# A change to a kernel

A Trainium2 kernel in Tile. Each change is traced through the code before it is run; then its result is given, and at the end why.

## The inputs

The reference program's inputs, by name, type and shape:

~~~text
x: float32 [3125, 256]
src: int32 [50000]
dst: int32 [50000]
edge_attr_64: float32 [50000, 64]
edge_weight: float32 [50000]
L0_gnn_W: float32 [256, 256]
L0_gnn_att_src: float32 [8, 32]
L0_gnn_att_dst: float32 [8, 32]
L0_gnn_bias: float32 [256]
L0_gnn_ln_w: float32 [256]
L0_gnn_ln_b: float32 [256]
L0_ffn_router_w: float32 [8, 256]
L0_ffn_w1: float32 [8, 256, 256]
L0_ffn_b1: float32 [8, 256]
L0_ffn_w2: float32 [8, 256, 256]
L0_ffn_b2: float32 [8, 256]
L1_gnn_W1: float32 [256, 576]
L1_gnn_b1: float32 [256]
L1_gnn_W2: float32 [256, 256]
L1_gnn_b2: float32 [256]
L1_gnn_W_ih: float32 [768, 256]
L1_gnn_b_ih: float32 [768]
L1_gnn_W_hh: float32 [768, 256]
L1_gnn_b_hh: float32 [768]
L1_ffn_router_w: float32 [32, 256]
L1_ffn_router_b: float32 [32]
L1_ffn_W1: float32 [32, 256, 64]
L1_ffn_b1: float32 [32, 64]
L1_ffn_W2: float32 [32, 64, 256]
L1_ffn_b2: float32 [32, 256]
L2_gnn_weight: float32 [256, 256]
L2_gnn_bias: float32 [256]
L2_ffn_Wr: float32 [256, 8]
L2_ffn_br: float32 [8]
L2_ffn_W1: float32 [8, 256, 256]
L2_ffn_b1: float32 [8, 256]
L2_ffn_g1: float32 [8, 256]
L2_ffn_be1: float32 [8, 256]
L2_ffn_m1: float32 [8, 256]
L2_ffn_v1: float32 [8, 256]
L2_ffn_W2: float32 [8, 256, 256]
L2_ffn_b2: float32 [8, 256]
L2_ffn_g2: float32 [8, 256]
L2_ffn_be2: float32 [8, 256]
L2_ffn_m2: float32 [8, 256]
L2_ffn_v2: float32 [8, 256]
L2_ffn_Wo: float32 [8, 256, 256]
L2_ffn_bo: float32 [8, 256]
L3_gnn_c1_w1: float32 [256, 256]
L3_gnn_c1_b1: float32 [256]
L3_gnn_c1_w2: float32 [256, 256]
L3_gnn_c1_b2: float32 [256]
L3_gnn_c1_g: float32 [256]
L3_gnn_c1_b: float32 [256]
L3_gnn_bn1_g: float32 [256]
L3_gnn_bn1_b: float32 [256]
L3_gnn_c2_w1: float32 [256, 256]
L3_gnn_c2_b1: float32 [256]
L3_gnn_c2_w2: float32 [256, 256]
L3_gnn_c2_b2: float32 [256]
L3_gnn_c2_g: float32 [256]
L3_gnn_c2_b: float32 [256]
L3_gnn_bn2_g: float32 [256]
L3_gnn_bn2_b: float32 [256]
L3_ffn_gate_w: float32 [256, 16]
L3_ffn_gate_b: float32 [16]
L3_ffn_w1: float32 [16, 256, 512]
L3_ffn_b1: float32 [16, 512]
L3_ffn_w2: float32 [16, 512, 256]
L3_ffn_b2: float32 [16, 256]
L3_ffn_gamma: float32 [256]
L3_ffn_beta: float32 [256]
~~~

## The kernel

This version passes the check below. Parts that the changes do not touch are left out, as marked.

~~~python
from contextlib import ExitStack, contextmanager, nullcontext
import concourse.bass as bass
import concourse.tile as tile
from concourse import bass_isa, mybir
from concourse._compat import with_exitstack
from concourse.masks import make_identity
F32 = mybir.dt.float32
BF16 = mybir.dt.bfloat16
I32 = mybir.dt.int32
U32 = mybir.dt.uint32
AF = mybir.ActivationFunctionType
OP = mybir.AluOpType
AX = mybir.AxisListType
PSUM = bass.MemoryType.PSUM
P = 128
N = 3125
D = 256
E = 50000
NT = 25
NR = NT * P
LAST = N - (NT - 1) * P
G = 8
NG = 49
NE = NG * G * P
ET = NG * G
K = 2
TR = NR + P
W = D + 8
HEADS = 8
BLOCKS = [(s, min(512, NR - s)) for s in range(0, NR, 512)]
# ... lines 31 to 33 left out
GF = 14
def tiles(k, n, T):
    return (k * N - n) // T + n
SLOTS = max(T * tiles(k, n, T) for k, n, T in ((2, 8, 256), (1, 32, 128), (2, 16, 256)))
# ... lines 38 to 40 left out
W_FIRST = [max(0, int(_edge(t, -1) // P)) for t in range(NT)]
W_LAST = [min(ET - 1, int(-(-_edge(t + 1, 1) // P)) - 1) for t in range(NT)]
W_LAST[NT - 1] = ET - 1
WIN = [[t for t in range(NT) if W_FIRST[t] <= i <= W_LAST[t]] for i in range(ET)]
BT = 18
# ... lines 46 to 51 left out
B_FULL = [int(_count(t, -1) // P) for t in range(NT)]
RUNS = []
for _i in range(ET):
    if RUNS and WIN[_i] == RUNS[-1][2]:
        RUNS[-1][1] = _i + 1
    else:
        RUNS.append([_i, _i + 1, WIN[_i]])
# ... lines 59 to 61 left out
def gnn_ffn_kernel(ctx: ExitStack, tc: tile.TileContext, I: dict, out: bass.AP):
    nc = tc.nc
    V, S, PE = nc.vector, nc.scalar, nc.tensor
# ... lines 65 to 74 stand in the diff
    iota32 = const.tile([P, 32], F32, name="iota32")
    nc.gpsimd.iota(iota32, pattern=[[1, 32]], base=0, channel_multiplier=0,
                   allow_small_or_imprecise_dtypes=True)
    ones1 = const.tile([1, P], F32, name="ones1")
    V.memset(ones1, 1.0)
    zero = const.tile([P, W], F32, name="zero")
    V.memset(zero, 0.0)
    x = const.tile([P, NT, D], F32, name="x")
# ... lines 83 to 96 stand in the diff
    nc.gpsimd.iota(iota256, pattern=[[1, 2 * P]], base=0, channel_multiplier=0,
                   allow_small_or_imprecise_dtypes=True)
    node_id = const.tile([P, NT], F32, name="node_id")
    nc.gpsimd.iota(node_id, pattern=[[P, NT]], base=0, channel_multiplier=1,
                   allow_small_or_imprecise_dtypes=True)
    iota1 = const.tile([P, P], F32, name="iota1")
    nc.gpsimd.iota(iota1, pattern=[[1, P]], base=1, channel_multiplier=0, allow_small_or_imprecise_dtypes=True)
    valid = const.tile([P, NT], F32, name="valid")
    V.tensor_scalar(valid, node_id, N - 0.5, None, op0=OP.is_lt)
    upper = const.tile([P, P], F32, name="upper")
    V.memset(upper, 1.0)
    nc.gpsimd.affine_select(out=upper, in_=upper, compare_op=OP.is_gt, fill=0.0, base=0,
# ... lines 109 to 116 stand in the diff
    sloc = const.tile([P, ET], F32, name="sloc")
# ... lines 118 to 123 stand in the diff
        V.tensor_tensor(dloc, colf["dst"], dloc, op=OP.subtract)
        V.tensor_tensor(wid, dloc, wid, op=OP.is_lt)
        V.scalar_tensor_tensor(wid, dloc, 0.0, wid, op0=OP.is_ge, op1=OP.mult)
        ok = p.tile([P, 1], F32, name="win_ok")
        V.tensor_reduce(ok, wid, AX.X, OP.min)
        col1 = p.tile([P, 1], F32, name="win_1")
        V.memset(col1, 1.0)
        pt = ps.tile([1, 1], F32, name="win_p")
        PE.matmul(pt, ok, col1, start=True, stop=True)
        okf = p.tile([1, 1], F32, name="win_f")
        V.tensor_scalar(okf, pt, P - 0.5, None, op0=OP.is_gt)
        V.tensor_scalar(stile, colf["src"], 1.0 / P, -(P - 1.0) / (2.0 * P), op0=OP.mult, op1=OP.add)
        V.tensor_scalar(stile, stile, 1.5 * 2.0 ** 23, 1.5 * 2.0 ** 23, op0=OP.add, op1=OP.subtract)
        nc.gpsimd.iota(wid, pattern=[[P, ET]], base=0, channel_multiplier=1, allow_small_or_imprecise_dtypes=True)
        V.tensor_scalar(wid, wid, E - 0.5, float(NT), op0=OP.is_ge, op1=OP.mult)
        V.tensor_tensor(stile, stile, wid, op=OP.max)
        V.scalar_tensor_tensor(sloc, stile, -float(P), colf["src"], op0=OP.mult, op1=OP.add)
        V.tensor_scalar(sloc, sloc, 1.0, None, op0=OP.add)
        rt = p.tile([P, NT + 1], F32, name="win_rt")
# ... lines 143 to 146 left out
        po, pc = (ps.tile([P, NT + 1], F32, name="win_p" + k) for k in "oc")
        PE.matmul(pc, ones, rt, start=True, stop=True)
        PE.matmul(po, upper, rt, start=True, stop=True)
        V.scalar_tensor_tensor(sadj, iota256[:, :NT + 1], float(BT * P), po, op0=OP.mult, op1=OP.add)
        V.tensor_scalar(sadj, sadj, -1.0, None, op0=OP.add)
        lo, hi = p.tile([1, NT], F32, name="win_lo"), p.tile([1, NT], F32, name="win_hi")
        for a, b in ((0, NT - 1), (NT - 1, NT)):
            V.tensor_scalar(hi[:, a:b], pc[0:1, a:b], B_TILES[a] * P + 0.5, None, op0=OP.is_lt)
            V.tensor_scalar(lo[:, a:b], pc[0:1, a:b], B_FULL[a] * P - 0.5, None, op0=OP.is_gt)
        V.tensor_tensor(lo, lo, hi, op=OP.mult)
        V.tensor_reduce(hi[:, 0:1], lo, AX.X, OP.min)
# ... lines 158 to 166 stand in the diff
            row = (b * BT + B_FULL[b]) * P
            nc.sync.dma_start(slot_r[row:row + n * P].rearrange("(k p) w -> p k w", p=P),
                              zero[:, :D + 1].unsqueeze(1).to_broadcast([P, n, D + 1]))
    def tables(name, width):
        tabs = [tc.dram_tile([TR, width], F32, name=f"{name}{i}") for i in range(K)]
        for t in tabs:
            nc.sync.dma_start(t.rearrange("(p a) w -> p a w", p=P),
                              zero[:, :width].unsqueeze(1).to_broadcast([P, TR // P, width]))
# ... lines 175 to 183 left out
        V.tensor_tensor(r, r, v, op=OP.mult)
        V.tensor_tensor(r, r, s, op=OP.add)
        V.tensor_scalar(o, r, 0.5, None, op0=OP.mult)
    def rsqrt(pool, o, v, eps, tag):
        t = pool.tile(list(v.shape), F32, name=tag + "_e")
        V.tensor_scalar(t, v, eps, None, op0=OP.add)
        root(pool, t, t, tag)
        V.reciprocal(o, t)
    def norm_tiles(p, src, dst, t0, n):
        st = p.tile([P, n, 6], F32, name="ln_st")
        mv = p.tile([P, n, 2], F32, name="ln_mv")
        rs = p.tile([P, n], F32, name="ln_rs")
        for t in range(n):
            V.bn_stats(st[:, t], src[:, t0 + t])
            V.bn_aggr(mv[:, t], st[:, t])
        rsqrt(p, rs, mv[:, :, 1], EPS, "ln")
        for t in range(n):
            V.tensor_scalar(dst[:, t0 + t], src[:, t0 + t], mv[:, t, 0:1], rs[:, t:t + 1],
                            op0=OP.subtract, op1=OP.mult)
    def layernorm(src, dst):
        with tc.tile_pool(name="ln", bufs=1) as p:
            norm_tiles(p, src, dst, 0, NT)
    def transpose_nodes(src, dst):
        with tc.tile_pool(name="tps", bufs=3, space=PSUM) as ps:
            for s, n in BLOCKS:
                for c in range(2):
                    pt = ps.tile([P, 512], F32, name="tp")
# ... lines 211 to 215 left out
    def transposed(src):
        nonlocal xnT
        with tc.tile_pool(name="xt", bufs=1) as p:
            xnT = p.tile([P, 2, NR], F32, name="xnT")
            transpose_nodes(src, xnT)
            yield
    def load_w(pool, name, rows=2, cols=D):
        t = pool.tile([P, rows, cols], F32, name="w_" + name)
        nc.scalar.dma_start(t, I[name].rearrange("(k p) c -> p k c", p=P))
        return t
    def load_t(pool, name):
        t = pool.tile(list(I[name].shape), F32, name="a_" + name)
# ... lines 228 to 230 left out
        t = pool.tile([P, n], F32, name="b_" + name)
        nc.scalar.dma_start(t, bc_rows(I[name], n))
        return t
# ... lines 234 to 239 stand in the diff
            for g in range(NG):
                gs = slice(g * G, (g + 1) * G)
                row = p.tile([P, G, P], I32, name="e_row")
                kr = I[key + "_row"]
                nc.sync.dma_start(row.rearrange("p t j -> p (t j)"),
# ... lines 245 to 284 left out
    def window_sums(width, messages, scaled, consume):
        with tc.tile_pool(name="wedge", bufs=2) as p, \
                tc.tile_pool(name="wedge_eq", bufs=6) as pe, \
                tc.tile_pool(name="wedge_acc", bufs=3, space=PSUM) as pacc, \
                tc.tile_pool(name="wedge_ps", bufs=3, space=PSUM) as ps:
# ... lines 290 to 309 left out
    def split3(pool, o, v):
        shape = list(v.shape)
        r = pool.tile(shape, F32, name="sp_r")
        V.tensor_copy(o[:, :, 0], v)
        V.tensor_tensor(r, v, o[:, :, 0], op=OP.subtract)
        V.tensor_copy(o[:, :, 1], r)
        V.tensor_tensor(r, r, o[:, :, 1], op=OP.subtract)
        V.tensor_copy(o[:, :, 2], r)
    def dst_hot(pool, g, bufs=None):
        row = pool.tile([P, GF * P], I32, name="w_row", bufs=1)
        kr = I["dst_row"]
        nc.sync.dma_start(row, bass.AP(tensor=kr.tensor, offset=kr.offset + g * GF * P,
                                       ap=[[0, P], [1, GF * P]]))
        hot = {}
# ... lines 324 to 326 left out
            hot[t] = pool.tile([P, GF * P], BF16, name=f"w_hot{k}", **({"bufs": bufs} if bufs else {}))
# ... lines 328 to 330 left out
    def from_dst(o, hot, i, parts, width, start=True):
# ... lines 332 to 336 left out
    def logits(pool, wname, n, bname=None):
# ... lines 338 to 340 left out
        per = min(NT, 512 // n)
        with tc.tile_pool(name="lg_ps", bufs=2, space=PSUM) as ps:
            for t0 in range(0, NT, per):
# ... lines 344 to 349 left out
                pv = pt[:, :m * n].rearrange("p (t e) -> p t e", e=n)
# ... lines 351 to 363 left out
        hot = []
# ... lines 365 to 371 left out
        hot, mx = best(pool, lg, n, 2)
# ... lines 373 to 376 left out
        V.tensor_scalar(w0, r, 1.0, None, op0=OP.add)
        V.reciprocal(w0, w0)
        V.tensor_tensor(r, r, w0, op=OP.mult)
        c, d = (pool.tile([P, NT, n], F32, name="t2" + k) for k in "cd")
        V.tensor_tensor(c, hot[0], w0.unsqueeze(2).to_broadcast([P, NT, n]), op=OP.mult)
        V.tensor_tensor(d, hot[1], r.unsqueeze(2).to_broadcast([P, NT, n]), op=OP.mult)
        V.tensor_tensor(c, c, d, op=OP.add)
        return hot, (w0, r), c
    def transpose_small(pool, src, n, name):
        dst = pool.tile([n, NR], F32, name=name)
        with tc.tile_pool(name="ts_ps", bufs=2, space=PSUM) as ps:
            for s, m in BLOCKS:
                pt = ps.tile([n, 512], F32, name="ts_p")
                for u in range(m // P):
# ... lines 391 to 404 stand in the diff
                tc.tile_pool(name="ex_py", bufs=3, space=PSUM) as ppy:
            for e in range(n):
                ws = []
                for i, (name, f, _) in enumerate(layers):
                    w = wp.tile([P, 2, f], F32, name=f"ex_w{i}")
# ... lines 410 to 412 left out
                wl = wp.tile([P, nf, D], F32, name="ex_wl")
# ... lines 414 to 436 left out
    def slots(pool, hot, n, T):
        m = tiles(len(hot), n, T)
        h = pool.tile([P, n, NT], F32, name="sl_h")
        hv = h.rearrange("p e t -> p t e")
        vb = valid.unsqueeze(2).to_broadcast([P, NT, n])
        if len(hot) == 1:
            V.tensor_tensor(hv, hot[0], vb, op=OP.mult)
        else:
            V.tensor_tensor(hv, hot[0], hot[1], op=OP.add)
            V.tensor_tensor(hv, hv, vb, op=OP.mult)
# ... lines 447 to 459 stand in the diff
        V.tensor_tensor_scan(end, zero[:, 0:1].to_broadcast([P, n]), cnt, 0.0, OP.add, OP.add)
        V.tensor_tensor(adj, adj, cum[:, :, NT - 1], op=OP.subtract)
# ... lines 462 to 474 stand in the diff
            V.tensor_tensor(h.rearrange("p e t -> p t e"), o, cum.rearrange("p e t -> p t e"), op=OP.mult)
            f = pool.tile([P, NT], F32, name=f"sl_f{k}")
            V.tensor_reduce(f, h.rearrange("p e t -> p t e"), AX.X, OP.add)
            V.scalar_tensor_tensor(f, f, node_id[:, 0:1], valid, op0=OP.subtract, op1=OP.mult)
# ... lines 479 to 485 stand in the diff
        groups.append(key)
        def put(idx, rows):
            d = nc.gpsimd.indirect_dma_start(out=table, in_=rows, in_offset=None,
                                             out_offset=bass.IndirectOffsetOnAxis(ap=idx, axis=0)).ins
            if len(names) == count - 1:
                for name in names[:-1]:
                    tc.add_manual_dep(d, name, mybir.DependencyInfo(mybir.DependencyClass.Sync,
                                                                    mybir.DependencyReason.DATA), reason="the last")
            elif names:
                tc.declare_no_dep(d, group=key, reason="rows of their own")
# ... lines 496 to 510 stand in the diff
                    tc.tile_pool(name="se_ph", bufs=4, space=PSUM) as pph, \
                    tc.tile_pool(name="se_py", bufs=2, space=PSUM) as ppy:
                last = None
                def load(i):
                    nonlocal last
                    with tc.issue_after(last.ins) if last else nullcontext():
                        e = nc.values_load(eid[0:1, i:i + 1], engines=[mybir.EngineType.SP],
# ... lines 518 to 524 stand in the diff
                        for u in range(nu):
# ... lines 526 to 535 stand in the diff
                    for j in range(nj):
                        ph = pph.tile([P, T], F32, name="se_ph")
                        for c in range(2):
                            PE.matmul(ph[:fp], w[:, c * f + j * P:c * f + j * P + fp], xT[:, c],
                                      start=c == 0, stop=c == 1)
                        S.activation(h[:fp, j], ph[:fp], act, bias=w[:fp, o1 + j:o1 + j + 1])
                    if i + 1 < m:
                        nxt = load(i + 1)
                    py = ppy.tile([P, nu, D], F32, name="se_py")
                    kp = P if f >= P else f + 1
                    for u in range(nu):
# ... lines 547 to 549 left out
                    y = hp.tile([P, nu, D], F32, name="se_y")
                    if f < P:
                        V.tensor_scalar(y, py, 0.0, None, op0=OP.max)
                    else:
# ... lines 554 to 566 stand in the diff
        exs = p.tile([P, NT, 8], F32, name="exs")
        w = load_w(p, "L0_gnn_W")
        with transposed(xn), tc.tile_pool(name="gat_ps", bufs=3, space=PSUM) as ps, \
                tc.tile_pool(name="gat_t", bufs=2) as tp:
            att = {k: load_bc(tp, "L0_gnn_" + k, D) for k in ("att_src", "att_dst")}
            for t in range(NT):
                pt = ps.tile([P, D], F32, name="gat_p")
                for c in range(2):
                    PE.matmul(pt, xnT[:, c, t * P:(t + 1) * P], w[:, c], start=c == 0, stop=c == 1)
                S.copy(hs[:, t, :D], pt)
            for t0 in range(0, NT, 5):
                ts = slice(t0, t0 + 5)
# ... lines 579 to 598 left out
    def gat():
# ... lines 600 to 602 left out
        with tc.tile_pool(name="gat", bufs=1) as p:
# ... lines 604 to 620 left out
            with tc.tile_pool(name="gat_o", bufs=2) as op_:
# ... lines 622 to 624 left out
                def normalise(t0, n, s):
                    ts = slice(t0, t0 + n)
# ... lines 627 to 643 left out
                for t0 in range(0, NT, 5):
                    ts = slice(t0, t0 + 5)
                    b3 = [P, 5, D]
# ... lines 647 to 649 left out
    def add_two(acc, w):
        def add(t, g):
            for k in range(2):
                V.scalar_tensor_tensor(acc[:, t], g[:, k], w[k][:, t:t + 1], acc[:, t], op0=OP.mult, op1=OP.add)
        return add
    def moe_gelu():
        layernorm(x, xn)
        with tc.tile_pool(name="m0", bufs=1) as p:
            with transposed(xn):
                lg = logits(p, "L0_ffn_router_wT", 8)
            hot, w, c = top2(p, lg, 8)
# ... lines 661 to 667 stand in the diff
        whh = load_w(p, "L1_gnn_W_hhT", 2, 3 * D)
        bih = load_t(p, "L1_gnn_b_ih_col")
        bhh = load_t(p, "L1_gnn_b_hh_col")
        bsum = p.tile([P, 6], F32, name="bsum")
        V.tensor_tensor(bsum, bih, bhh, op=OP.add)
# ... lines 673 to 728 left out
    def block_transposed(pool, ps, src, t0, nt, name):
        o = pool.tile([P, 2, 512], F32, name=name)
        for c in range(2):
            pt = ps.tile([P, 512], F32, name="bt_p")
            for u in range(nt):
                PE.transpose(pt[:, u * P:(u + 1) * P], src[:, t0 + u, c * P:(c + 1) * P], ident)
            S.copy(o[:, c, :nt * P], pt[:, :nt * P])
        return o
    class Router:
        def __init__(self, p, n, count, wname, bname=None, bias=None):
# ... lines 739 to 744 left out
        def block(self, sp, bp, ps, t0, nt, acc=None):
            n, ts = self.n, slice(t0, t0 + nt)
            norm_tiles(sp, x, xn, t0, nt)
            xT = block_transposed(bp, ps, xn, t0, nt, "ro_xT")
            pt = ps.tile([P, 512], F32, name="bt_p")
# ... lines 750 to 754 left out
            pv = pt[:, :nt * n].rearrange("p (t e) -> p t e", e=n)
# ... lines 756 to 766 left out
            b3 = [P, nt, n]
# ... lines 768 to 782 left out
            pt = ps.tile([P, 512], F32, name="bt_p")
# ... lines 784 to 786 left out
            S.copy(cT[:, :nt * P], pt[:n, :nt * P])
            for t in range(0, nt, 2):
                m = min(2, nt - t)
                pt = ps.tile([P, 512], F32, name="bt_p")
                for v in range(m):
                    PE.matmul(pt[:, v * D:(v + 1) * D], cT[:, (t + v) * P:(t + v + 1) * P], self.bias,
# ... lines 793 to 801 stand in the diff
                zero_slots()
                zero_buckets(slot_r)
                a_parts = p.tile([P, NT, 3, 16], BF16, name="gw_ap")
                with tc.tile_pool(name="gw_s", bufs=1) as tp:
                    split3(tp, a_parts, ad)
                with tc.tile_pool(name="gw_e", bufs=2) as ep, tc.tile_pool(name="gw_eq", bufs=6) as eqp, \
                        tc.tile_pool(name="gw_b", bufs=2) as bp, tc.tile_pool(name="gw_t", bufs=1) as sp, \
                        tc.tile_pool(name="gw_acc", bufs=3, space=PSUM) as pacc, \
                        tc.tile_pool(name="gw_pa", bufs=2, space=PSUM) as ppa, \
                        tc.tile_pool(name="gw_bt", bufs=3, space=PSUM) as pbt:
# ... lines 812 to 814 left out
                    acc = {}
                    def consume(t, s):
                        b3 = [P, HEADS, D // HEADS]
# ... lines 818 to 825 left out
                        if t % 4 == 3 or t == NT - 1:
                            t0 = t - t % 4
                            nt = t + 1 - t0
                            ts = slice(t0, t + 1)
                            norm_tiles(sp, xn, xn, t0, nt)
                            b3 = [P, nt, D]
# ... lines 832 to 836 left out
                    for g in range(ET // GF):
# ... lines 838 to 844 left out
                        pv = pa[:, :GF * 16].rearrange("p (u k) -> p u k", k=16)
# ... lines 846 to 857 left out
                        for u in range(GF):
# ... lines 859 to 862 left out
                            for k, t in enumerate(WIN[i]):
                                if i == W_FIRST[t]:
                                    acc[t] = pacc.tile([P, 512], F32, name="gw_acc")
                                    own = bp.tile([P, W], F32, name="gw_own")
                                    V.tensor_tensor(own[:, :D].rearrange("p (h c) -> p h c", h=HEADS),
# ... lines 868 to 870 left out
                                    V.tensor_copy(own[:, D:], exs[:, t])
                                    PE.matmul(acc[t][:, :W], ident, own, start=True, stop=False)
                                PE.matmul(acc[t][:, :W], eq[:, k * P:(k + 1) * P], m[:, u],
# ... lines 874 to 880 stand in the diff
        p_tab = tc.dram_tile([NR, D], F32, name="mp_p")
        q_tab = tc.dram_tile([NR, D], F32, name="mp_q")
        with transposed(xn), tc.tile_pool(name="mp", bufs=1) as p:
            w1 = {k: load_w(p, "L1_gnn_W1T_" + k) for k in "ab"}
            w1c = load_t(p, "L1_gnn_W1T_c")
            b1 = load_bc(p, "L1_gnn_b1", D)
            with tc.tile_pool(name="mp_ps", bufs=4, space=PSUM) as ps, tc.tile_pool(name="mp_t", bufs=3) as tp:
                for t0 in range(0, NT, 5):
                    o = {k: tp.tile([P, 5, D], F32, name="mp_o" + k) for k in "ab"}
# ... lines 890 to 921 left out
            with tc.tile_pool(name="gru", bufs=2) as q, \
                    tc.tile_pool(name="gru_ps", bufs=3, space=PSUM) as ps, \
                    tc.tile_pool(name="gru_pt", bufs=2, space=PSUM) as pst:
                for s, n in BLOCKS:
                    block(q, ps, pst, s, n, load_sums(q, tabs, W, s // P, n // P), xnT[:, :, s:s + n])
    def bucket_slots(p, pos):
        acc = p.tile([P, ET], F32, name="bk_pos")
        for b in range(NT + 1):
            eq, cum = (p.tile([P, ET], F32, name="bk_" + k, bufs=2) for k in ("eq", "cum"))
            V.tensor_scalar(eq, stile, float(b), None, op0=OP.is_equal)
            V.tensor_tensor_scan(cum, zero[:, 0:1].to_broadcast([P, ET]), eq, sadj[:, b:b + 1], OP.add, OP.add)
            V.tensor_tensor(cum if b else acc, cum, eq, op=OP.mult)
            if b:
                V.tensor_tensor(acc, acc, cum, op=OP.add)
# ... lines 936 to 961 stand in the diff
                    r = ep.tile([P, GF, D + 1], F32, name="mq_r", bufs=3)
                    V.tensor_copy(r[:, :, D], sloc[:, g * GF:(g + 1) * GF])
                    for u in range(0, GF, 2):
                        pt = ps.tile([P, 2, D], F32, name="mq_pe")
                        for v in range(2):
                            i = g * GF + u + v
                            PE.matmul(pt[:, v], ea[:, (u + v) * P:(u + v + 1) * P], w1c, start=True, stop=False)
                            from_dst(pt[:, v], hot, i, q_parts, D, start=False)
                        S.copy(r[:, u:u + 2, :D], pt)
# ... lines 971 to 973 left out
        with tc.tile_pool(name="mb", bufs=1) as p, tc.tile_pool(name="mb_e", bufs=2) as ep, \
                tc.tile_pool(name="mb_b", bufs=2) as bp, tc.tile_pool(name="mb_g", bufs=1) as gp, \
                tc.tile_pool(name="mb_acc", bufs=2, space=PSUM) as pacc, \
# ... lines 977 to 983 left out
            for s, n in BLOCKS:
# ... lines 985 to 991 left out
                for u in range(n // P):
# ... lines 993 to 1000 left out
                    acc = pacc.tile([P, 512], F32, name="mb_acc")
                    for k0 in range(0, B_TILES[b], GB):
                        m = min(GB, B_TILES[b] - k0)
                        r = ep.tile([P, GB, D + 1], F32, name="mb_r", bufs=3)
                        row = (b * BT + k0) * P
# ... lines 1006 to 1018 left out
                        for h0 in range(0, m, 2):
# ... lines 1020 to 1025 left out
                            S.activation(f[:, h0:h1, :D], f[:, h0:h1, :D], AF.Relu)
                        for k in range(m):
                            PE.matmul(acc[:, :W], eq[:, k], f[:, k], start=k0 + k == 0, stop=k0 + k == B_TILES[b] - 1)
                    S.copy(seg[:, u], acc[:, :W])
                block(gp, gps, gpt, s, n, seg, hT)
    def moe_top1():
        layernorm(x, xn)
        with tc.tile_pool(name="m1", bufs=1) as p:
# ... lines 1034 to 1041 stand in the diff
        V.tensor_tensor(sq, v, v, op=OP.mult)
        V.tensor_scalar(a, sq, 1 / 13, 1 / 11, op0=OP.mult, op1=OP.add)
        for k in (9, 7, 5, 3, 1):
            V.tensor_tensor(a, a, sq, op=OP.mult)
            V.tensor_scalar(a, a, 1 / k, None, op0=OP.add)
        V.tensor_tensor(a, a, v, op=OP.mult)
        V.tensor_scalar(b, v, -1.0, 1.0, op0=OP.mult, op1=OP.add)
        V.reciprocal(b, b)
        V.scalar_tensor_tensor(b, v, 1.0, b, op0=OP.add, op1=OP.mult)
        S.activation(b, b, AF.Ln)
        V.scalar_tensor_tensor(b, b, 0.5, a, op0=OP.mult, op1=OP.subtract)
        V.tensor_scalar(sq, v, 0.25, None, op0=OP.is_ge)
        V.tensor_tensor(b, b, sq, op=OP.mult)
        V.tensor_tensor(o, a, b, op=OP.add)
# ... lines 1056 to 1059 left out
    def hyper():
# ... lines 1061 to 1067 left out
        with tc.tile_pool(name="hy_x", bufs=1) as px:
# ... lines 1069 to 1112 left out
            with tc.tile_pool(name="hy", bufs=1) as p:
# ... lines 1114 to 1162 left out
                with transposed(u), tc.tile_pool(name="hy_ps", bufs=3, space=PSUM) as ps:
# ... lines 1164 to 1221 left out
        with transposed(xn), tc.tile_pool(name="m2", bufs=1) as p:
# ... lines 1223 to 1248 left out
    def hyper_bn(h_tab):
        layernorm(x, xn)
        x_tab = tc.dram_tile([NR, D + 1], F32, name="hy_x")
        with ExitStack() as st:
            def pool(name, bufs, space=None):
                return st.enter_context(tc.tile_pool(name=name, bufs=bufs, space=space) if space
# ... lines 1255 to 1630 left out
    def hconvs(windowed, h_tab1=None):
# ... lines 1632 to 1634 left out
        with tc.tile_pool(name="hc", bufs=1) as p:
            hT = p.tile([P, 2, NR], F32, name="hc_hT")
            def conv(c, inT):
# ... lines 1638 to 1642 left out
                if not ready:
# ... lines 1644 to 1646 left out
                    with ExitStack() as st:
# ... lines 1648 to 1650 left out
                        ps = st.enter_context(tc.tile_pool(name="hc_ps", bufs=4, space=PSUM))
# ... lines 1652 to 1674 left out
                with tc.tile_pool(name="hc_a", bufs=2) as q, \
                        tc.tile_pool(name="hc_pt", bufs=1 if windowed else 3, space=PSUM) as pst, \
                        tc.tile_pool(name="hc_pa", bufs=1 if windowed else 3, space=PSUM) as ps:
# ... lines 1678 to 1726 left out
            with tc.tile_pool(name="hc_f", bufs=3, space=PSUM) as ps, tc.tile_pool(name="hc_ft", bufs=2) as tp:
                for t in range(NT):
# ... lines 1729 to 1731 left out
                    r = tp.tile([P, D], F32, name="hc_fr")
                    V.tensor_tensor(r, xn[:, t], pt, op=OP.add)
                    V.scalar_tensor_tensor(x[:, t], r, 0.0, x[:, t], op0=OP.max, op1=OP.add)
    def moe_relu():
        layernorm(x, xn)
        with tc.tile_pool(name="m3", bufs=1) as p:
            gamma = load_bc(p, "L3_ffn_gamma", D)
            beta = load_bc(p, "L3_ffn_beta", D)
# ... lines 1740 to 1766 stand in the diff
        hconvs(True, h_tab)
        moe_relu()
# ... lines 1769 to 1774 stand in the diff
        mpnn()
        moe_top1()
        hyper()
# ... lines 1778 to 1785 stand in the diff
        return np.ascontiguousarray(a)
    i = {k: np.asarray(v) for k, v in inputs.items()}
    o = {"x": c(i["x"])}
    for k in ("src", "dst"):
        v = np.concatenate([i[k], np.full(NE - E, N, i[k].dtype)])
        o[k + "_row"] = v
        o[k + "_col"] = c(v.reshape(ET, P).T)
    v = np.concatenate([i["edge_weight"], np.zeros(NE - E, i["edge_weight"].dtype)])
    o["ew_col"] = c(v.reshape(ET, P).T)
# ... lines 1795 to 1809 left out
    def lanes(w1, b1, w2, b2=None):
        n, _, f = w1.shape
# ... lines 1812 to 1842 left out
~~~

## The check

Each version is built for the chip and then run in the instruction-level simulator with its race detector on. The run must end, and the outputs must be finite and agree with the reference within bounds. A version can fail by a data race, a semaphore race, a deadlock, NaN or inf, wrong values, a read of memory that it has not written, or a refusal by the build. The simulator fills memory that was never written with NaN and refuses most reads of bytes that still belong to an earlier tile. Tile gives a tile its slot at its first write; tiles of one tag take their slots in the order in which the code first writes them, while other ready work may be reordered; a deadlock over slots is found when the kernel is built.

## Change 1, to the kernel above

~~~diff
--- before.py
+++ after.py
@@ -65,10 +65,6 @@
     const = ctx.enter_context(tc.tile_pool(name="const", bufs=1))
     ident = const.tile([P, P], F32, name="ident")
     make_identity(nc, ident)
-    lower = const.tile([P, P], F32, name="lower")
-    V.memset(lower, 1.0)
-    nc.gpsimd.affine_select(out=lower, in_=lower, compare_op=OP.is_gt, fill=0.0, base=0,
-                            pattern=[[-1, P]], channel_multiplier=1)
     spare = const.tile([P, 1], F32, name="spare")
     nc.gpsimd.iota(spare, pattern=[[0, 1]], base=NR, channel_multiplier=1,
                    allow_small_or_imprecise_dtypes=True)
@@ -83,14 +79,13 @@
     V.memset(x[:, NT - 1], 0.0)
     nc.sync.dma_start(x[:, :NT - 1], I["x"][:(NT - 1) * P].rearrange("(t p) d -> p t d", p=P))
     nc.sync.dma_start(x[:LAST, NT - 1], I["x"][(NT - 1) * P:])
-    xn = const.tile([P, NT, D], F32, name="xn")
+    xw = const.tile([P, NT, D + 1], F32, name="xn")
+    xn = xw[:, :, :D]
     xnT = None
     col, colf, lead = {}, {}, {}
     for k in ("src", "dst"):
         col[k] = const.tile([P, ET], I32, name=k + "_col")
         nc.scalar.dma_start(col[k], I[k + "_col"])
-        colf[k] = const.tile([P, ET], F32, name=k + "_colf")
-        V.tensor_copy(colf[k], col[k])
     ew = const.tile([P, ET], F32, name="ew")
     nc.scalar.dma_start(ew, I["ew_col"])
     iota256 = const.tile([P, 2 * P], F32, name="iota256")
@@ -109,8 +104,8 @@
                             pattern=[[1, P]], channel_multiplier=-1)
     ones = const.tile([P, P], F32, name="ones")
     V.memset(ones, 1.0)
-    slot_x = tc.dram_tile([SLOTS + P, D], F32, name="slot_x")
-    slot_y = tc.dram_tile([SLOTS + P, D], F32, name="slot_y")
+    slot_x = tc.dram_tile([SLOTS + P, D + 1], F32, name="slot_x")
+    rows_y = tc.dram_tile([2 * NR + P, D], F32, name="rows_y")
     dloc = const.tile([P, ET], F32, name="dloc")
     flag = const.tile([1, 1], I32, name="flag")
     stile = const.tile([P, ET], F32, name="stile")
@@ -118,6 +113,9 @@
     sadj = const.tile([P, NT + 1], F32, name="sadj")
     with tc.tile_pool(name="win", bufs=1) as p, tc.tile_pool(name="win_ps", bufs=1, space=PSUM) as ps:
         wid = p.tile([P, ET], F32, name="win_w")
+        for k in ("src", "dst"):
+            colf[k] = p.tile([P, ET], F32, name=k + "_colw")
+            V.tensor_copy(colf[k], col[k])
         for a, b, ts in RUNS:
             nc.gpsimd.memset(dloc[:, a:b], float(ts[0] * P))
             nc.gpsimd.memset(wid[:, a:b], float(len(ts) * P))
@@ -158,9 +156,10 @@
         V.tensor_tensor(okf, okf, hi[:, 0:1], op=OP.mult)
         V.tensor_copy(flag, okf)
     def zero_slots():
-        for tab, n in ((slot_x, SLOTS + P), (slot_y, P)):
-            nc.sync.dma_start(tab[:n].rearrange("(a p) w -> p a w", p=P),
-                              zero[:, :D].unsqueeze(1).to_broadcast([P, n // P, D]))
+        nc.sync.dma_start(slot_x.rearrange("(a p) w -> p a w", p=P),
+                          zero[:, :D + 1].unsqueeze(1).to_broadcast([P, SLOTS // P + 1, D + 1]))
+        for k in range(2):
+            nc.sync.dma_start(rows_y[P + k * NR + N:P + (k + 1) * NR], zero[:NR - N, :D])
     def zero_buckets(slot_r):
         for b in range(NT):
             n = B_TILES[b] - B_FULL[b]
@@ -234,6 +233,7 @@
     def gather(dst, table, idx):
         nc.gpsimd.indirect_dma_start(out=dst, out_offset=None, in_=table,
                                      in_offset=bass.IndirectOffsetOnAxis(ap=idx, axis=0))
+    lower = None
     def edge_sums(key, tabs, width, messages, scaled, first):
         with tc.tile_pool(name="edge", bufs=2) as p, \
                 tc.tile_pool(name="edge_ps", bufs=6, space=PSUM) as ps:
@@ -391,14 +391,15 @@
                     PE.transpose(pt[:, u * P:(u + 1) * P], src[:, s // P + u], ident)
                 V.tensor_copy(dst[:, s:s + m], pt[:, :m])
         return dst
-    def add_expert_bias(pool, c, n, bname, acc):
+    def add_expert_bias(pool, c, n, bname, acc, o=None):
+        o = acc if o is None else o
         cT = transpose_small(pool, c, n, "cT")
         b = load_t(pool, bname)
         with tc.tile_pool(name="eb_ps", bufs=2, space=PSUM) as ps:
             for t in range(NT):
                 pt = ps.tile([P, D], F32, name="eb_p")
                 PE.matmul(pt, cT[:, t * P:(t + 1) * P], b, start=True, stop=True)
-                V.tensor_tensor(acc[:, t], acc[:, t], pt, op=OP.add)
+                V.tensor_tensor(o[:, t], acc[:, t], pt, op=OP.add)
     def experts(pool, n, layers, last, c, acc):
         with tc.tile_pool(name="ex_w", bufs=2) as wp, tc.tile_pool(name="ex_h", bufs=2) as hp, \
                 tc.tile_pool(name="ex_ph", bufs=4, space=PSUM) as pph, \
@@ -447,13 +448,14 @@
         cum = pool.tile([P, n, NT], F32, name="sl_c")
         V.tensor_tensor_scan(cum.rearrange("p e t -> p (e t)"), zero[:, 0:1].to_broadcast([P, n * NT]),
                              h.rearrange("p e t -> p (e t)"), 0.0, OP.add, OP.add)
-        rt, adj, cnt = (pool.tile([P, n], F32, name="sl_" + k) for k in ("rt", "adj", "cnt"))
+        rt, adj, cnt, total = (pool.tile([P, n], F32, name="sl_" + k) for k in ("rt", "adj", "cnt", "tot"))
         V.tensor_reduce(rt, h, AX.X, OP.add)
         with tc.tile_pool(name="sl_ps", bufs=1, space=PSUM) as ps:
             po, pc = ps.tile([P, n], F32, name="sl_po"), ps.tile([P, n], F32, name="sl_pc")
             PE.matmul(pc, ones, rt, start=True, stop=True)
             PE.matmul(po, upper, rt, start=True, stop=True)
-            V.tensor_scalar(cnt, pc, 1.0 / T, (T - 1) / (2.0 * T), op0=OP.mult, op1=OP.add)
+            V.tensor_copy(total, pc)
+            V.tensor_scalar(cnt, total, 1.0 / T, (T - 1) / (2.0 * T), op0=OP.mult, op1=OP.add)
             V.tensor_scalar(cnt, cnt, 2.0 ** 23, 2.0 ** 23, op0=OP.add, op1=OP.subtract)
             V.tensor_tensor(adj, po, rt, op=OP.add)
         end = pool.tile([P, n], F32, name="sl_e")
@@ -462,13 +464,13 @@
         V.tensor_tensor(cnt, end, cnt, op=OP.subtract)
         V.scalar_tensor_tensor(adj, cnt, float(T), adj, op0=OP.mult, op1=OP.add)
         V.tensor_scalar(adj, adj, P - 1.0, None, op0=OP.add)
-        le = pool.tile([1, m, n], F32, name="sl_le")
-        V.tensor_tensor(le, end[0:1].unsqueeze(1).to_broadcast([1, m, n]),
-                        iota256[0:1, :m].unsqueeze(2).to_broadcast([1, m, n]), op=OP.is_le)
-        ef = pool.tile([1, m], F32, name="sl_ef")
+        le = pool.tile([P, m, n], F32, name="sl_le")
+        V.tensor_tensor(le, cnt.unsqueeze(1).to_broadcast([P, m, n]),
+                        iota256[:, :m].unsqueeze(2).to_broadcast([P, m, n]), op=OP.is_le)
+        ef = pool.tile([P, m], F32, name="sl_ef")
         V.tensor_reduce(ef, le, AX.X, OP.add)
         eid = pool.tile([1, m], I32, name="sl_eid")
-        V.tensor_scalar(eid, ef, n - 1.0, None, op0=OP.min)
+        V.tensor_scalar(eid, ef[0:1], -1.0, None, op0=OP.add)
         V.tensor_tensor(cum, cum, adj.unsqueeze(2).to_broadcast([P, n, NT]), op=OP.add)
         pos = []
         for k, o in enumerate(hot):
@@ -479,7 +481,17 @@
             i = pool.tile([P, NT], I32, name=f"sl_i{k}")
             V.tensor_scalar(i, f, node_id[:, 0:1], None, op0=OP.add)
             pos.append(i)
-        return pos, eid
+        V.scalar_tensor_tensor(adj, cnt, float(T), total, op0=OP.mult, op1=OP.add)
+        V.tensor_copy(end[:, 0:1], adj[:, 0:1])
+        V.tensor_tensor(end[:, 1:], adj[:, 1:], adj[:, :n - 1], op=OP.subtract)
+        V.tensor_tensor(le, le, end.unsqueeze(1).to_broadcast([P, m, n]), op=OP.mult)
+        V.tensor_reduce(ef, le, AX.X, OP.add)
+        V.scalar_tensor_tensor(ef, iota256[:, :m], -float(T), ef, op0=OP.mult, op1=OP.add)
+        lim = pool.tile([P, m, T // P], F32, name="sl_lim")
+        for u in range(T // P):
+            V.tensor_scalar(lim[:, :, u], ef, -float(u * P), node_id[:, 0:1], op0=OP.add, op1=OP.is_gt)
+            V.tensor_scalar(lim[:, :, u], lim[:, :, u], 2.0 ** 20, node_id[:, 0:1], op0=OP.mult, op1=OP.add)
+        return pos, eid, lim
     groups = []
     def scatter(table, count):
         names, key = [], f"scatter{len(groups)}"
@@ -496,15 +508,21 @@
             tc.add_to_no_dep_group(key, d)
             names.append(d.name)
         return put
-    def sparse_experts(hot, n, T, name, f, act, add, beside=iter(())):
+    def sparse_experts(hot, n, T, name, f, act, beside=iter(()), meanwhile=None):
         m, nu, nj, fp = tiles(len(hot), n, T), T // P, -(-f // P), min(f, P)
         o1, o2 = 2 * f, 2 * f + nj
         with tc.tile_pool(name="se", bufs=1) as p:
-            pos, eid = slots(p, hot, n, T)
+            V.tensor_scalar(xw[:, :, D], node_id, float(P), None, op0=OP.add)
+            pos, eid, lim = slots(p, hot, n, T)
             put = scatter(slot_x[:P + m * T], len(hot) * NT)
             for k in range(len(hot)):
                 for t in range(NT):
-                    put(pos[k][:, t:t + 1], xn[:, t])
+                    if k:
+                        V.tensor_scalar(xw[:, t, D:], xw[:, t, D:], float(NR), None, op0=OP.add)
+                    put(pos[k][:, t:t + 1], xw[:, t])
+            back = scatter(rows_y, m * nu)
+            if meanwhile:
+                meanwhile()
             with tc.tile_pool(name="se_w", bufs=4) as wp, tc.tile_pool(name="se_x", bufs=3) as xp, \
                     tc.tile_pool(name="se_h", bufs=3) as hp, \
                     tc.tile_pool(name="se_pt", bufs=2, space=PSUM) as ppt, \
@@ -518,7 +536,7 @@
                                            min_val=0, max_val=n - 1)
                     w = wp.tile([P, o2 + nj * D], F32, name="se_w")
                     last = nc.sync.dma_start(w, I[name][bass.ds(e * P, P)])
-                    r = xp.tile([P, nu, D], F32, name="se_r")
+                    r = xp.tile([P, nu, D + 1], F32, name="se_r")
                     nc.sync.dma_start(r, slot_x[P + i * T:P + (i + 1) * T].rearrange("(u p) d -> p u d", p=P))
                     pt = ppt.tile([P, 2, T], F32, name="se_pt")
                     for c in range(2):
@@ -526,10 +544,12 @@
                             PE.transpose(pt[:, c, u * P:(u + 1) * P], r[:, u, c * P:(c + 1) * P], ident)
                     xT = xp.tile([P, 2, T], F32, name="se_xT")
                     V.tensor_copy(xT, pt)
-                    return w, xT
+                    to = xp.tile([P, nu], I32, name="se_to")
+                    V.tensor_tensor(to, r[:, :, D], lim[:, i], op=OP.min)
+                    return w, xT, to
                 nxt = load(0)
                 for i in range(m):
-                    w, xT = nxt
+                    w, xT, to = nxt
                     h = hp.tile([P, nj, T], F32, name="se_h")
                     if f < P:
                         V.memset(h[f:f + 1], 1.0)
@@ -554,13 +574,21 @@
                         out_y = V.tensor_copy(y, py)
                         with tc.issue_after(out_y.ins):
                             next(beside, None)
-                    nc.gpsimd.dma_start(slot_y[P + i * T:P + (i + 1) * T].rearrange("(u p) d -> p u d", p=P), y)
-            with tc.tile_pool(name="se_g", bufs=6) as gp:
-                for t in range(NT):
-                    g = gp.tile([P, len(hot), D], F32, name="se_g")
-                    for k in range(len(hot)):
-                        gather(g[:, k], slot_y[:P + m * T], pos[k][:, t:t + 1])
-                    add(t, g)
+                    for u in range(nu):
+                        back(to[:, u:u + 1], y[:, u])
+        def collect(pool, t0, nt):
+            g = pool.tile([P, len(hot), 4, D], F32, name="se_g")[:, :, :nt]
+            for k in range(len(hot)):
+                row = P + k * NR + t0 * P
+                nc.sync.dma_start(g[:, k], rows_y[row:row + nt * P].rearrange("(t p) d -> p t d", p=P))
+            return g
+        return collect
+    def gathered(collect, add):
+        with tc.tile_pool(name="se_g", bufs=3) as gp:
+            for s, n in BLOCKS:
+                g = collect(gp, s // P, n // P)
+                for u in range(n // P):
+                    add(s // P + u, g[:, :, u])
     def attention(p, h_tab):
         hs = p.tile([P, NT, W], F32, name="hs")
         ad = p.tile([P, NT, 16], F32, name="ad")
@@ -661,7 +689,7 @@
             for t0 in range(0, NT, 5):
                 V.tensor_tensor(x[:, t0:t0 + 5], x[:, t0:t0 + 5], xn[:, t0:t0 + 5], op=OP.add)
             add_expert_bias(p, c, 8, "L0_ffn_b2", x)
-            sparse_experts(hot, 8, 256, "L0_ffn_lanes", 256, AF.Gelu, add_two(x, w))
+            gathered(sparse_experts(hot, 8, 256, "L0_ffn_lanes", 256, AF.Gelu), add_two(x, w))
     def gru(p):
         w2 = load_w(p, "L1_gnn_W2T")
         wih = load_w(p, "L1_gnn_W_ihT", 2, 3 * D)
@@ -793,9 +821,9 @@
                               start=True, stop=True)
                 V.tensor_tensor(acc[:, t0 + t:t0 + t + m], acc[:, t0 + t:t0 + t + m],
                                 pt[:, :m * D].rearrange("p (t d) -> p t d", d=D), op=OP.add)
-    def gat_gelu(slot_r, beside):
+    def gat_gelu(mp, slot_r, beside):
         h_tab = tc.dram_tile([NR, W], F32, name="gat_h")
-        with tc.tile_pool(name="m0", bufs=1) as mp:
+        if True:
             router = Router(mp, 8, 2, "L0_ffn_router_wT", bias="L0_ffn_b2")
             with tc.tile_pool(name="gw", bufs=1) as p:
                 hs, ad, exs = attention(p, h_tab)
@@ -874,7 +902,7 @@
                                           start=False, stop=i == W_LAST[t])
                                 if i == W_LAST[t]:
                                     consume(t, acc.pop(t)[:, :W])
-            sparse_experts(router.hot, 8, 256, "L0_ffn_lanes", 256, AF.Gelu, add_two(x, router.w), beside)
+            return sparse_experts(router.hot, 8, 256, "L0_ffn_lanes", 256, AF.Gelu, beside), router.w
     def mpnn():
         layernorm(x, xn)
         tabs = tables("mp", W)
@@ -936,26 +964,41 @@
             if b == NT:
                 V.tensor_copy(pos, acc)
             yield
-    def mpnn_buckets(pos, slot_r):
-        layernorm(x, xn)
-        with tc.tile_pool(name="mq", bufs=1) as p:
+    def mpnn_buckets(pos, slot_r, collect, weights):
+        with tc.tile_pool(name="mq", bufs=1) as p, tc.tile_pool(name="mq_t", bufs=1) as tp, \
+                tc.tile_pool(name="mq_ps", bufs=2, space=PSUM) as pbt:
             q_parts = p.tile([P, NT, 3, D], BF16, name="mq_q")
             w1c = load_t(p, "L1_gnn_W1T_c")
-            with transposed(xn), tc.tile_pool(name="mq_w", bufs=1) as wp, \
-                    tc.tile_pool(name="mq_ps", bufs=4, space=PSUM) as ps, tc.tile_pool(name="mq_t", bufs=2) as tp:
-                w1b = load_w(wp, "L1_gnn_W1T_b")
-                for t0 in range(0, NT, 5):
-                    o = tp.tile([P, 5, D], F32, name="mq_o")
-                    for t in range(5):
-                        pt = ps.tile([P, D], F32, name="mq_pt")
+            w1b = load_w(p, "L1_gnn_W1T_b")
+            add = add_two(x, weights)
+            def prepare(s, n):
+                t0, nt = s // P, n // P
+                g = collect(tp, t0, nt)
+                for u in range(nt):
+                    add(t0 + u, g[:, :, u])
+                norm_tiles(tp, x, xn, t0, nt)
+                xT = block_transposed(tp, pbt, xn, t0, nt, "mq_xT")
+                for t in range(0, nt, 2):
+                    m = min(2, nt - t)
+                    pt = pbt.tile([P, 512], F32, name="bt_p")
+                    for v in range(m):
                         for c in range(2):
-                            PE.matmul(pt, xnT[:, c, (t0 + t) * P:(t0 + t + 1) * P], w1b[:, c],
+                            PE.matmul(pt[:, v * D:(v + 1) * D], xT[:, c, (t + v) * P:(t + v + 1) * P], w1b[:, c],
                                       start=c == 0, stop=c == 1)
-                        S.copy(o[:, t], pt)
-                    split3(tp, q_parts[:, t0:t0 + 5], o)
+                    pv = pt[:, :m * D].rearrange("p (t d) -> p t d", d=D)
+                    o = q_parts[:, t0 + t:t0 + t + m]
+                    r = tp.tile([P, 2, D], F32, name="mq_r3")[:, :m]
+                    S.copy(o[:, :, 0], pv)
+                    V.tensor_tensor(r, pv, o[:, :, 0], op=OP.subtract)
+                    S.copy(o[:, :, 1], r)
+                    V.tensor_tensor(o[:, :, 2], r, o[:, :, 1], op=OP.subtract)
+            blocks = list(BLOCKS)
             put = scatter(slot_r, ET)
             with tc.tile_pool(name="mq_e", bufs=2) as ep, tc.tile_pool(name="mq_p", bufs=4, space=PSUM) as ps:
                 for g in range(ET // GF):
+                    ahead = WIN[min((g + 2) * GF, ET) - 1][-1]
+                    while blocks and blocks[0][0] <= ahead * P:
+                        prepare(*blocks.pop(0))
                     ea = ep.tile([64, GF * P], F32, name="mq_ea")
                     nc.sync.dma_start(ea, I["edge_attrT"][:, g * GF * P:(g + 1) * GF * P])
                     hot = dst_hot(ep, g)
@@ -1034,8 +1077,8 @@
             with transposed(xn):
                 lg = logits(p, "L1_ffn_router_wT", 32, "L1_ffn_router_b")
             hot, _ = best(p, lg, 32, 1)
-            sparse_experts(hot, 32, 128, "L1_ffn_lanes", 64, AF.Relu,
-                           lambda t, g: V.tensor_tensor(x[:, t], x[:, t], g[:, 0], op=OP.add))
+            gathered(sparse_experts(hot, 32, 128, "L1_ffn_lanes", 64, AF.Relu),
+                     lambda t, g: V.tensor_tensor(x[:, t], x[:, t], g[:, 0], op=OP.add))
     def artanh(pool, o, v, tag):
         shape = list(v.shape)
         sq, a, b = (pool.tile(shape, F32, name=f"{tag}_{k}") for k in ("sq", "a", "b"))
@@ -1740,27 +1783,42 @@
             with transposed(xn):
                 lg = logits(p, "L3_ffn_gate_w", 16, "L3_ffn_gate_b")
             hot, w, c = top2(p, lg, 16)
-            def add(t, g):
-                if t == 0:
-                    add_expert_bias(p, c, 16, "L3_ffn_b2", xn)
-                add_two(xn, w)(t, g)
-            sparse_experts(hot, 16, 256, "L3_ffn_lanes", 512, AF.Relu, add)
-            layernorm(xn, xn)
-            for t0 in range(0, NT, 5):
-                ts = slice(t0, t0 + 5)
-                b3 = [P, 5, D]
-                V.tensor_tensor(xn[:, ts], xn[:, ts], gamma.unsqueeze(1).to_broadcast(b3), op=OP.mult)
-                V.tensor_tensor(x[:, ts], x[:, ts], beta.unsqueeze(1).to_broadcast(b3), op=OP.add)
-                V.tensor_tensor(x[:, ts], x[:, ts], xn[:, ts], op=OP.add)
+            def later():
+                for t0 in range(0, NT, 5):
+                    ts = slice(t0, t0 + 5)
+                    V.tensor_tensor(x[:, ts], x[:, ts], beta.unsqueeze(1).to_broadcast([P, 5, D]), op=OP.add)
+                    yield
+            side, y = later(), p.tile([P, NT, D], F32, name="m3_y")
+            collect = sparse_experts(hot, 16, 256, "L3_ffn_lanes", 512, AF.Relu, side,
+                                     lambda: add_expert_bias(p, c, 16, "L3_ffn_b2", xn, y))
+            for _ in side:
+                pass
+            add = add_two(y, w)
+            with tc.tile_pool(name="se_g", bufs=3) as gp, tc.tile_pool(name="m3_s", bufs=2) as sp:
+                for s0, n in BLOCKS:
+                    t0, nt = s0 // P, n // P
+                    ts = slice(t0, t0 + nt)
+                    g = collect(gp, t0, nt)
+                    for u in range(nt):
+                        add(t0 + u, g[:, :, u])
+                    norm_tiles(sp, y, xn, t0, nt)
+                    V.tensor_tensor(xn[:, ts], xn[:, ts], gamma.unsqueeze(1).to_broadcast([P, nt, D]), op=OP.mult)
+                    V.tensor_tensor(x[:, ts], x[:, ts], xn[:, ts], op=OP.add)
+                    for a, b in ((t0, min(t0 + nt, NT - 1)),):
+                        if a < b:
+                            nc.sync.dma_start(out[a * P:b * P].rearrange("(t p) d -> p t d", p=P), x[:, a:b])
+                    if t0 + nt == NT:
+                        nc.sync.dma_start(out[(NT - 1) * P:], x[:LAST, NT - 1])
     layernorm(x, xn)
     in_windows = nc.values_load(flag[0:1, 0:1], min_val=0, max_val=1)
     with tc.If(in_windows == 1) as branch:
         slot_r = tc.dram_tile([B_ROWS + 2 * P, D + 1], F32, name="slot_r")
         with tc.tile_pool(name="bk", bufs=1) as p:
             pos = p.tile([P, ET], I32, name="bk_i")
-            with tc.tile_pool(name="bk_t", bufs=1) as tp:
-                gat_gelu(slot_r, bucket_slots(tp, pos))
-            mpnn_buckets(pos, slot_r)
+            with tc.tile_pool(name="m0", bufs=1) as mp:
+                with tc.tile_pool(name="bk_t", bufs=1) as tp:
+                    collect, weights = gat_gelu(mp, slot_r, bucket_slots(tp, pos))
+                mpnn_buckets(pos, slot_r, collect, weights)
         moe_top1()
         h_tab = tc.dram_tile([NR, D], F32, name="hc_tabc1")
         hyper_bn(h_tab)
@@ -1769,6 +1827,12 @@
     with branch.Else(), tc.tile_pool(name="lead", bufs=1) as p:
         for k in ("src", "dst"):
             lead[k] = p.tile([P, ET], I32, name=k + "_lead")
+            colf[k] = p.tile([P, ET], F32, name=k + "_colf")
+            V.tensor_copy(colf[k], col[k])
+        lower = p.tile([P, P], F32, name="lower")
+        V.memset(lower, 1.0)
+        nc.gpsimd.affine_select(out=lower, in_=lower, compare_op=OP.is_gt, fill=0.0, base=0,
+                                pattern=[[-1, P]], channel_multiplier=1)
         zero_slots()
         gat()
         moe_gelu()
@@ -1778,8 +1842,6 @@
         moe_bn()
         hconvs(False)
         moe_relu()
-    nc.sync.dma_start(out[:(NT - 1) * P].rearrange("(t p) d -> p t d", p=P), x[:, :NT - 1])
-    nc.sync.dma_start(out[(NT - 1) * P:], x[:LAST, NT - 1])
 def layout(inputs):
     import numpy as np
     def c(a):
~~~

### Trace

1. The hunks in order.
 - Const: `lower` goes; `xn` becomes a view of `xw` [P,25,257]; `colf` moves to pool `win`; `slot_x` is 257 wide; `rows_y` [6528,256] replaces `slot_y`.
 - `zero_slots`: clears `slot_x` and the tail rows of `rows_y`.
 - `lower = None`; `add_expert_bias` gains `o`.
 - `slots`: `total`, `le`/`ef` on all partitions, new `eid`, new `lim`.
 - `sparse_experts`: column D carries a target row, `se_to` holds indices, `back` scatters results, `collect` reads them; `gathered` is new.
 - `gat_gelu` takes pool `mp` and returns collect and weights.
 - `mpnn_buckets`: per-block `prepare`, pools `mq_t` and `mq_ps`.
 - `moe_top1`, `moe_gelu`, `moe_relu`: use collect; `moe_relu` stores `out`.
 - Else rebuilds `colf` and `lower`.

2. Shapes. m = 32, 56, 40 for (2,8,256), (1,32,128), (2,16,256), from 6242//256+8, 3093//128+32 and 6234//256+16. SLOTS = 10240, so `slot_x` has 10368 rows = 81*128, matching `SLOTS // P + 1`. `zero` is 264 wide, so `zero[:, :D + 1]` is legal. `rows_y[P + k * NR + N:P + (k + 1) * NR]` is 75 rows, matching `zero[:NR - N, :D]`.

3. Is `eid` right? `cnt` at that point is the start tile of each expert (`V.tensor_tensor(cnt, end, cnt, op=OP.subtract)`). Starts never fall and start[0] = 0, so `le` counts at least 1 and `ef - 1` lies in 0..n-1. An empty expert shares its start with the next, and the later one wins. Trailing tiles select n-1. Closed by `V.tensor_scalar(eid, ef[0:1], -1.0, None, op0=OP.add)`.

4. Is `lim` right? `adj` is overwritten only after `cum` and `pos` used it. adj[e] = start*T + total, `end` holds its differences, and the sum over `le` telescopes to adj of the last started expert. Subtracting i*T gives the filled rows of tile i. Example: expert 0 with 300 rows, T=256. Tile 0 gives 300, tile 1 gives 44; u=0 keeps p<44, u=1 compares -84>p and keeps none. Kept rows get 2^20+p, others p. The largest target is 128+3200+3199 = 6527, below 2^20 and inside `rows_y`. A trailing tile gives at most 0, so nothing is kept. `total` is written on every partition through `ones`.

5. Who writes column D before it is read? `V.tensor_scalar(xw[:, :, D], node_id, float(P), ...)` sets 128+node for every tile; the second pass adds 3200 per tile before its put. The overwrite of `xw[:, t, D:]` after the first put reads it is an ordinary tracked write after read. Invalid nodes have pos = p, so their records land in spare rows below 128. Unused slot rows hold zeros from `zero_slots` or stale targets of an earlier layer; `min` with `lim` = p sends them to row p or row 0, all below P. `collect` starts at row P.

6. Do repeated indices matter? A fresh unused tile sends all its rows to row 0 in one scatter. The Trainium skill's DMA page says a repeated row keeps one writer's data; row 0 is never read. Several `back` calls write those spare rows under `declare_no_dep`. Whether the detector objects is tested by the earlier form: the puts of k=0 and k=1 for tile 24 both write spare rows 53 to 127 in one group, with no order between them.

7. Are all rows read by `collect` written? Each valid node and k owns one kept slot, so rows 128+k*3200+node are written for node<3125; the rest come from `zero_slots`, called in both branches before use. The count `m * nu` is 64, 56 or 80, and the loop `for u in range(nu)` calls `back` exactly that often. The last call takes `add_manual_dep` on all but the newest predecessor and keeps its natural dependence on that one, so readers follow it.

8. Slots over the loop. `se_to` has 3 buffers. At trip i, `load(i + 1)` writes the next while i is still to be read by `back`; two live tiles. First trip: to0, to1. Middle, i=15: to15, to16. Last, i=m-1: one. `se_y` has 3 and is read only by its own `back`. No cycle forms.

9. `beside`: in `gat_gelu`, 32 trips serve the 26 steps of `bucket_slots`; so `pos` is finished. In `moe_relu`, 5 yields fit in 40 trips, and `for _ in side` drains any rest. `y` is written by `add_expert_bias(..., xn, y)` for all 25 tiles before `add` reads it, and `xn` is overwritten only afterwards by `norm_tiles(sp, y, xn, t0, nt)`.

10. `prepare` order. Group g asks for tiles up to `WIN[min((g + 2) * GF, ET) - 1][-1]`, one group ahead; tile indices rise with i, so `q_parts` for group g exists. For g=0 it looks at WIN[27]; for g=13 at WIN[209]; for g=26 already at WIN[391], whose last entry is 24 because `W_LAST[NT - 1] = ET - 1`, and 3072 <= 3072 releases the last block. All of `xn` is then normalised for the later phase. The last block has nt=1: `m = 1`, `[:, :m]` and `[:, :, :nt]` read only written parts.

11. Operands in `prepare`. `V.tensor_tensor(r, pv, o[:, :, 0], ...)` has one PSUM input. ScalarE writes bf16 to SBUF, not PSUM. The matmul output is 2*256 fp32, one bank; the two column halves open and close in turn, each finishing its c loop before the next start. Banks: `mq_ps` 2 + `mq_p` 4 = 6 of 8.

12. SBUF in `moe_relu`, Else branch, bytes per partition: const 65952, lead 6784, m3 about 53500 (`y` 25600, cT 12800), se about 7300, `se_w` 32896, `se_x` 12480, `se_h` 18432. About 197300, below about 208 KiB.

13. SBUF in the `mpnn_buckets` edge loop: const 65952; bk 1568; m0 about 2944 (its exact tiles are left out); mq 38400+1024+2048 = 41472; `mq_t` 8192+4096+2048 plus small, about 14620; `mq_e` ea 14336, `w_row` 7168, `mq_r` 43200; hot tiles 7168 each. With three hot tags: 191260+21504 = about 212770. That is just under the limit of about 212,800. The number of hot tags and the Router tiles are in left-out lines, so this is tight and undecided; it is the place where a refusal is possible. Three tags is plausible: node tiles are 16 edge tiles apart, and a group of 14 with a margin of at most 4 each side can meet three.

14. Correction to a natural doubt over `m0`: `router.w` must outlive `gat_gelu`, and it does, since `with tc.tile_pool(name="m0", bufs=1) as mp` encloses `mpnn_buckets`.

15. `colf` in the window branch would name released tiles after pool `win`. The printed readers are inside `win`; Else writes fresh ones under the same keys, and `lower` is rebound in the same function scope before edge sums run. Readers in left-out lines cannot be judged.

16. `out`: blocks store tiles 0–3 … 20–23, then the last block has a=b=24 and stores only `x[:LAST, NT - 1]`. Every row is stored once, after its final add, in both branches.

17. Weighing. No printed line gives wrong data or a cycle. The riskiest new access is the result scatter through `to`, closed by `V.tensor_tensor(to, r[:, :, D], lim[:, i], op=OP.min)`. The remaining risk is space in step 13, then an unseen reader of `colf`. The forecast is a pass, with a build refusal for space as the likeliest alternative.

Verdict before the run: it passes the check (chance of passing: 71 in 100).

### Result

The version failed with a data race.

~~~text
RaceCondition: Single-core race (core 0)
WRITE(rows_y_98) without proper synchronization with prior op WRITE(rows_y_98) that updates DMASW0_49 to 7184, but this WRITE only waited on DMASW0_49 >= 7168. Both are SDMA packets (numbered per (queue, engine) ring, over the whole run, in the order their producers registered them): prior is packets on SWDGE queue 0 (qPoolDynamic) engines 0,1,2,3,4,5,6,7,8,9,10,11,12,13,14,15 (#448 on engine 0); current is packets on SWDGE queue 0 (qPoolDynamic) engines 0,1,2,3,4,5,6,7,8,9,10,11,12,13,14,15 (#449 on engine 0): the two DMAs spray these bytes over their engines differently (or the simulator doe [cut]
Prior Instruction I-6934 :  PL DMACopy wait:S[DVE_49]>=1416 out=[dt.float32@rows_y_98_set:[[256, 6528], [1, 256]]] in=[dt.float32@se_y_6924_set:[[512, 128], [1, 256]], dt.int32@se_to_6866_set:[[2, 128], [1, 1]], R[Pool_last_index_6932]] queue=qPoolDynamic mode=Copy oob_is_err=True cce_op=AluOpType.bypass single_packet=False ant_dge_precooked=False  update:S[DMASW0_49]+=16
Current Instruction I-6937 :  PL DMACopy wait:S[DMASW1_49]>=7168 out=[dt.float32@rows_y_98_set:[[256, 6528], [1, 256]]] in=[dt.float32@se_y_6924_set+256:[[512, 128], [1, 256]], dt.int32@se_to_6866_set+1:[[2, 128], [1, 1]], R[Pool_last_index_6935]] queue=qPoolDynamic mode=Copy oob_is_err=True cce_op=AluOpType.bypass single_packet=False ant_dge_precooked=False  update:S[DMASW1_49]+=16
~~~

## Trying a fix

Prior I-6934 and current I-6937 scatter `y[:, 0]` and `y[:, 1]` of one tile through `se_to` into `rows_y`. The prior raises DMASW0_49 to 7184; the current waits only for DMASW1_49 >= 7168. The message is cut after its remark on spraying. Free slots still hold the zeros of `zero_slots`, so `OP.min` gives row 0 from many partitions; stale targets give row p again in every call. `declare_no_dep` removes the order. Step 6 compares this with the tile 24 puts, but there the k=1 put is the last and waits for every earlier one through `add_manual_dep`. A repair must make the declaration true: a row of its own for each slot. Rows p alone would still repeat between calls, and writes within one ring are unordered. Dropping the declaration would undo the intended overlap.

~~~diff
--- before.py
+++ after.py
@@ -106,5 +106,5 @@
     V.memset(ones, 1.0)
     slot_x = tc.dram_tile([SLOTS + P, D + 1], F32, name="slot_x")
-    rows_y = tc.dram_tile([2 * NR + P, D], F32, name="rows_y")
+    rows_y = tc.dram_tile([P + 2 * NR + SLOTS, D], F32, name="rows_y")
     dloc = const.tile([P, ET], F32, name="dloc")
     flag = const.tile([1, 1], I32, name="flag")
@@ -491,5 +491,7 @@
         for u in range(T // P):
             V.tensor_scalar(lim[:, :, u], ef, -float(u * P), node_id[:, 0:1], op0=OP.add, op1=OP.is_gt)
-            V.tensor_scalar(lim[:, :, u], lim[:, :, u], 2.0 ** 20, node_id[:, 0:1], op0=OP.mult, op1=OP.add)
+            V.tensor_scalar(lim[:, :, u], lim[:, :, u], -(2.0 ** 20), node_id[:, 0:1], op0=OP.mult, op1=OP.add)
+            V.scalar_tensor_tensor(lim[:, :, u], iota256[:, :m], float(T), lim[:, :, u], op0=OP.mult, op1=OP.add)
+            V.tensor_scalar(lim[:, :, u], lim[:, :, u], float(P + 2 * NR + u * P), None, op0=OP.add)
         return pos, eid, lim
     groups = []
@@ -546,5 +548,5 @@
                     V.tensor_copy(xT, pt)
                     to = xp.tile([P, nu], I32, name="se_to")
-                    V.tensor_tensor(to, r[:, :, D], lim[:, i], op=OP.min)
+                    V.tensor_tensor(to, r[:, :, D], lim[:, i], op=OP.max)
                     return w, xT, to
                 nxt = load(0)
~~~

A kept slot has a negative limit, so `max` keeps its target of at most 6527. A free slot goes to 6528 + i*T + u*128 + p, at most 16767, the last row of the enlarged `rows_y`. Zero and stale records both lose to it, so no two slots share a row. All numbers stay exact in fp32. SBUF tiles are unchanged. The main risk is a second fault in the later phases, which the early stop may have hidden. Chance of passing: 77 in 100.

The patched version passed the check.

The run confirms the patch in the simulator, not on a chip; its three hunks were tested only together. It cures the fault: every free slot has its own row, with no added order. It costs DRAM space, `rows_y` growing from 6528 to 16768 rows, and two more VectorE instructions for each `u` in `slots`. The cause's "waits for every earlier one through `add_manual_dep`" is inexact: `names[:-1]` omits the newest, which the natural dependence covers. The patched run reports no other fault.

## Why change 1 failed

`tc.declare_no_dep(d, group=key, reason="rows of their own")` removes the order between scatters of one group, the last one excepted, so the rows of any two that nothing else orders have to be disjoint in fact, unread rows included. Before the change each tile stored its own range of `slot_y` with one plain DMA, so free slots met nowhere.

Only the checker objects: kept targets are distinct, overlaps lie below row P, and `collect` reads from `P + k * NR + t0 * P`. The Trainium skill's DMA page asks for indices that are unique within one DMA, since a repeated row keeps one writer's data; here no such row is read.

The trace in hindsight. Step 6 went wrong. It found that unused rows meet in row 0 under `declare_no_dep`, then excused it because "the puts of k=0 and k=1 for tile 24 both write spare rows 53 to 127 in one group, with no order between them." That order exists, by the rule that step 7 itself states for the last call. Spare records occur only in tile 24, so no unordered pair of puts overlapped; the precedent was false.

Its "row 0 is never read" is true, but it settles the values, not the detector, which the check runs. Its "in one scatter" is false for T=256: a tile goes out in two scatters, and the reported pair are the two of one tile. Step 17 then closed the scatter with the `OP.min` line, the line that makes the overlap. The space doubt of step 13 is settled by the result: the failing version built and ran until the race, and the patched version passed with the same SBUF tiles.

To carry over. When scatters are declared free of dependence, work out the index of every unused lane and require disjoint rows for any two calls that nothing else orders, even in a region nobody reads. Before citing an earlier overlap as accepted, find which call is the last in its group and so ordered.
